# A change to a kernel

A Trainium2 kernel in raw Bass. Each change is traced through the code before it is run; then its result is given, and at the end why.

## The inputs

From the reference program:

~~~python
kernel_name = 'mk_xattn_ffn_d4_seqx_r8_b4a5d9'
~~~

The reference program's inputs, by name, type and shape:

~~~text
x: float32 [4, 256, 128]
ctx_1024: float32 [4, 64, 128]
mask_BxS2_bf1: bool [4, 64]
mask_Bx1xSxS2_ik1: int32 [4, 1, 256, 64]
mask_Bx1x1xS2_ik0: int32 [4, 1, 1, 64]
L0_xattn_Wq: float32 [128, 1024]
L0_xattn_Wk: float32 [128, 256]
L0_xattn_Wv: float32 [128, 256]
L0_xattn_Wo: float32 [1024, 128]
L0_xattn_rel_pos_bias: float32 [16, 384]
L0_ffn_gate_w: float32 [8, 128]
L0_ffn_w_gate: float32 [8, 64, 128]
L0_ffn_w_up: float32 [8, 64, 128]
L0_ffn_w_down: float32 [8, 128, 64]
L1_xattn_W_fc: float32 [128, 128]
L1_xattn_b_fc: float32 [128]
L1_ffn_Wg: float32 [128, 8]
L1_ffn_bg: float32 [8]
L1_ffn_W1: float32 [8, 128, 512]
L1_ffn_b1: float32 [8, 512]
L1_ffn_W2: float32 [8, 512, 128]
L1_ffn_b2: float32 [8, 128]
L2_xattn_Wq: float32 [128, 128]
L2_xattn_bq: float32 [128]
L2_xattn_Wk: float32 [128, 128]
L2_xattn_bk: float32 [128]
L2_xattn_Wv: float32 [128, 128]
L2_xattn_bv: float32 [128]
L2_xattn_Wo: float32 [128, 128]
L2_xattn_bo: float32 [128]
L2_ffn_ln_scale: float32 [128]
L2_ffn_ln_bias: float32 [128]
L2_ffn_attn_w: float32 [128, 128]
L2_ffn_attn_b: float32 [128]
L2_ffn_gate_w: float32 [8, 128]
L2_ffn_w1: float32 [8, 128, 512]
L2_ffn_b1: float32 [8, 512]
L2_ffn_w2: float32 [8, 512, 128]
L2_ffn_b2: float32 [8, 128]
L2_ffn_next_w: float32 [128, 128]
L2_ffn_next_b: float32 [128]
L3_xattn_Wq: float32 [128, 128]
L3_xattn_bq: float32 [128]
L3_xattn_Wk: float32 [128, 128]
L3_xattn_bk: float32 [128]
L3_xattn_Wv: float32 [128, 128]
L3_xattn_bv: float32 [128]
L3_xattn_Wo: float32 [128, 128]
L3_xattn_bo: float32 [128]
L3_ffn_Wr: float32 [128, 8]
L3_ffn_br: float32 [8]
L3_ffn_W1: float32 [8, 128, 256]
L3_ffn_b1: float32 [8, 256]
L3_ffn_W2: float32 [8, 256, 128]
L3_ffn_b2: float32 [8, 128]
~~~

## The kernel

This version passes the check below. Parts that the changes do not touch are left out, as marked.

~~~python
from contextlib import ExitStack
import numpy as np
import concourse.bass as bass
from concourse import mybir
F32 = mybir.dt.float32
I32 = mybir.dt.int32
U32 = mybir.dt.uint32
U8 = mybir.dt.uint8
ALU = mybir.AluOpType
ACT = mybir.ActivationFunctionType
X_AXIS = mybir.AxisListType.X
P = 128
B, SQ, D = 4, 256, 128
SK = 64
T = B * SQ // P
TPB = SQ // P
H = 16
D0, KV0 = 64, 4
DH = D // H
NPAIR = H // 2
E = 8
I0 = 64
HID = {3: 512, 5: 512, 7: 256}
EPS = 1e-5
FILL = -float(2.0 ** 100)
RSQRT_SEED = float(0x5F3759DF)
# ... lines 27 to 95 stand in the diff
    "xT": [("T", "xT", "act")], "query0": [("S", "query0", "dve")],
# ... lines 97 to 103 stand in the diff
    "next5": [("S", "next5", "act")], "back": [("T", "back", "dve")],
}
def jobs_of(stage, p, i):
    if stage == "values":
        return [("S" if p == 0 else "M", "values", "dve")]
    if stage == "outT":
# ... lines 110 to 115 left out
class Ring:
    def __init__(self, name, slots, filled, emptied):
        self.slots, self.filled, self.emptied = slots, filled, emptied
        self.number, self.turn = {}, []
        for stage, p, i in SCHEDULE:
# ... lines 121 to 124 left out
    def slot(self, *job):
        return self.slots[self.number[job] % len(self.slots)]
    def full(self, *job):
        return self.filled, self.number[job] + 1
    def read(self, *job):
        reader, n = self.turn[self.number[job]]
        return self.emptied[reader], n
# ... lines 132 to 136 left out
class Mark:
    def __init__(self, sem, keys):
        self.sem, self.nth = sem, {k: n + 1 for n, k in enumerate(keys)}
    def at(self, *key):
        return self.sem, self.nth[key]
# ... lines 142 to 149 left out
def build(nc, x, ctxT, ctx2, consts, cols, mats, rows, bias2, gbias, relpos, mask0, mask1, mask2,
          wq0, wk0, wk0r, wv0, wo0, wg0, wu0, wd0, w1_3, w2_3, w1_5, w2_5, w1_7, w2_7, out):
    with ExitStack() as ctx:
        def sb(name, shape, dt=F32):
            return ctx.enter_context(nc.sbuf_tensor(name, [P] + shape, dt))
        def sem(name):
            return ctx.enter_context(nc.semaphore(name))
        X = sb("X", [T, D])
# ... lines 158 to 161 left out
        BIAS2 = sb("BIAS2", [2, P])
        GB = sb("GB", [2, E])
        CTXT = sb("CTXT", [B, 2, SK])
# ... lines 165 to 174 left out
        XN = sb("XN", [T, D])
        XT = sb("XT", [T, P])
        QT = sb("QT", [2, P])
        SM = sb("SM", [3, H, SK])
        PT = sb("PT", [2, NPAIR, P])
        KBD = sb("KBD", [2, H, SK])
        VEX = sb("VEX", [2, NPAIR, VX])
        KT = sb("KT", [B, SK])
        WORK = sb("WORK", [8704])
# ... lines 184 to 209 stand in the diff
        def col(name, k=0):
            o = COLS[name] + k
            return COL[:, o:o + 1]
        def mat(name):
            return MAT[:, MATS.index(name), :]
        def row(name):
# ... lines 216 to 219 left out
        IDENT, ROW0 = const("ident"), const("row0")
# ... lines 221 to 236 left out
        VBD0 = TAB0[:, 6144:8192].rearrange("p (b g k) -> p b g k", b=B, g=KV0)
        W1_5 = TAB0[:, 0:4096].rearrange("p (e f) -> p e f", e=E)
        W2_5 = TAB0[:, 4096:8192].rearrange("p (e c n) -> p e c n", e=E, c=4)
        T1, T2 = WORK[:, 0:1024], WORK[:, 1024:2048]
        QR = WORK[:, 2048:4096].rearrange("p (r n) -> p r n", r=2)
        QT0 = WORK[:, 4096:5120].rearrange("p (c q) -> p c q", c=NPAIR)
# ... lines 243 to 249 stand in the diff
        HT5 = WORK[:, 5120:6144].rearrange("p (r c q) -> p r c q", r=2, c=4)
        XN2 = WORK[:, 6144:7168].rearrange("p (t n) -> p t n", t=T)
        GP, UP = (WORK[:, 8192:8704], W0[:, 2048:2560]), (HALF[:, 0, :], W0[:, 2560:3072])
        TH, AT = (HALF[:, 1, :], HALF[:, 2, :]), HALF[:, 3, :]
        psS = [ctx.enter_context(nc.psum_tensor(f"psS{k}", [P, 1024], F32)) for k in range(2)]
        psT = [ctx.enter_context(nc.psum_tensor(f"psT{k}", [P, 512], F32)) for k in range(2)]
        psM = [ctx.enter_context(nc.psum_tensor(f"psM{k}", [P, 512], F32)) for k in range(2)]
# ... lines 257 to 267 stand in the diff
        rotated = Mark(sem("rotated"), staged("query0"))
        relmasked = Mark(sem("relmasked"), staged("query0"))
        kbd_ready = Mark(sem("kbd_ready"), staged("keys"))
        vex_ready = Mark(sem("vex_ready"), [(p, b) for p, b in staged("context") if p == 2])
        keys0_ready = Mark(sem("keys0_ready"), staged("keys0"))
# ... lines 273 to 281 stand in the diff
        zeroed_values = sem("zeroed_values")
        fills = sem("fills")
        stored = sem("stored")
        act_chain = sem("act_chain")
        dve_chain = sem("dve_chain")
        pool_chain = sem("pool_chain")
# ... lines 288 to 301 left out
        loaded = {name: sem(f"loaded_{name}") for name, _, _ in loads}
# ... lines 303 to 322 left out
        def _(pe):
# ... lines 324 to 331 left out
            for stage, p, i in SCHEDULE:
# ... lines 333 to 437 left out
                elif stage == "project":
                    o = claim(M, "project", p, i)
                    if p == 0:
                        if i == 0:
                            load_wait("wo0")
                        pe.wait_ge(*TR.read("outT1", p, i))
                        for c in range(NPAIR):
                            last = mm(o[:, 0:D], OT0[:, c, :], WO0[:, c, :], start=(c == 0), stop=(c == NPAIR - 1))
                    else:
                        if p == 2 and i == 0:
                            load_wait("mats", "rows")
                        pe.wait_ge(*TR.read("outT0", p, i))
                        mm(o[:, 0:D], OT[:, i % 2, :], mat(f"w{p}"), start=True, stop=False)
                        last = mm(o[:, 0:D], ROW0, row(f"b{p}"), start=False, stop=True)
                    last.then_inc(M.filled, 1)
                elif stage == "keys" and p in (4, 6) and i == 0:
                    o = claim(M, "keys", p, i)
                    mm(o[:, 0:256], mat(f"k{p}"), CTXT[:, :, 0, :], start=True, stop=True).then_inc(M.filled, 1)
                elif stage == "context" and p in (4, 6):
                    o = claim(M, "ctxv", p, i)
                    mm(o[:, 0:D], CTXT[:, i, :, :].rearrange("p h k -> p (h k)"), mat(f"v{p}"),
                       start=True, stop=False)
                    mm(o[:, 0:D], ROW0, row(f"v{p}"), start=False, stop=True).then_inc(M.filled, 1)
                elif stage == "logits":
# ... lines 462 to 469 stand in the diff
                    o = claim(S, "hidden0", p, i)
                    for n, w in enumerate((WG0, WU0)):
                        last = mm(o[:, 512 * n:512 * n + 512], XT[:, i, :], w, start=True, stop=True)
                    last.then_inc(S.filled, 1)
                elif stage == "gatedT":
                    pe.wait_ge(*gated_ready.at(p, i))
                    o = claim(TR, "gatedT", p, i)
                    for c in range(4):
                        last = tr(o[:, c * P:c * P + P], TH[i % 2][:, c * P:c * P + P], IDENT)
                    last.then_inc(TR.filled, 1)
                elif stage == "down0":
                    if i == 0:
                        load_wait("wd0")
                    o = claim(M, "down0", p, i)
                    pe.wait_ge(*TR.read("gatedT", p, i))
                    for c in range(4):
                        last = mm(o[:, 0:D], AT[:, c * P:c * P + P], WD0[:, c, :], start=(c == 0), stop=(c == 3))
                    last.then_inc(M.filled, 1)
# ... lines 488 to 501 stand in the diff
                        load_wait(f"w1_{p}")
                    o = claim(S, "hidden", p, i)
                    if e == 0:
                        pe.wait_ge(*TR.read("xT", p, TPB * b + 1))
                    xt = XT[:, TPB * b:TPB * b + TPB, :]
                    w = W1_3 if p == 3 else W1_7
                    for c in range(HID[p] // P):
                        last = mm(o[:, 256 * c:256 * c + 256], w[:, e, c * P:c * P + P], xt, start=True, stop=True)
                    last.then_inc(S.filled, 1)
                elif stage == "expert":
                    b, e = i
                    if b == 0 and e == 0:
                        load_wait(f"w2_{p}")
                    o = claim(M, "expert", p, i)
                    pe.wait_ge(*S.read("hidden", p, i))
                    w = W2_3 if p == 3 else W2_7
# ... lines 518 to 524 stand in the diff
                    o = claim(M, "mix", p, i)
                    t = TPB * i
                    pe.wait_ge(*TR.read("xT", p, t + 1))
                    mm(o[:, 0:256], mat("attn"), XT[:, t:t + TPB, :], start=True, stop=False)
                    for j in range(TPB):
                        last = mm(o[:, j * P:j * P + P], XN[:, t + j, :], IDENT, start=False, stop=(j == 1))
                    last.then_inc(M.filled, 1)
                elif stage == "hidden5":
                    if i == 0:
                        load_wait("w1_5")
                        pe.wait_ge(*M.read("mix", p, B - 1))
                    o = claim(S, "hidden5", p, i)
                    xa = XAT.rearrange("p (m q) -> p m q", m=2)[:, :, 64 * i:64 * i + 64]
                    for c in range(4):
                        last = mm(o[:, c * P:c * P + P], W1_5[:, i, c * P:c * P + P], xa, start=True, stop=True)
                    last.then_inc(S.filled, 1)
                elif stage == "expert5":
# ... lines 542 to 544 left out
                    pe.wait_ge(*S.read("hidden5", p, i))
# ... lines 546 to 559 left out
        def _(act):
            def run(out_, in_, func, bias=0.0, scale=1.0):
                return nc.scalar.activation(out_, in_, func, bias=bias, scale=scale)
            for stage, p, i in SCHEDULE:
# ... lines 564 to 629 left out
                elif stage == "keys" and p in (4, 6) and i == 0:
# ... lines 631 to 635 left out
                    run(KT[:, :, :].rearrange("p b k -> p (b k)"), M.slot("keys", p, i)[:, 0:256],
                        ACT.Identity, bias=col(f"bk{p}")).then_inc(M.emptied["act"], 1)
                elif stage == "context":
                    b = i
                    if p == 2 and b == 0:
                        act.wait_ge(zeroed_values, 5)
                        act.wait_ge(loaded["ctx2"], 16)
                    if b >= 2 or p > 2:
                        q, c = (p, b - 2) if b >= 2 else (p - 2, b + 2)
                        act.wait_ge(*M.full("values", q, TPB * c + 1))
                    if p in (4, 6):
                        act.wait_ge(*M.full("ctxv", p, b))
                    for h in range(2):
                        half = slice(64 * h, 64 * h + 64)
                        src = CTX2[half, b, :] if p == 2 else M.slot("ctxv", p, b)[half, 0:D]
                        ins = run(diagonal(half, b % 2, DH * h, 2 * DH, DH),
                                  src.rearrange("p (c h d) -> p c h d", h=2, d=DH)[:, :, h, :], ACT.Copy)
                        if h == 0:
                            ins.then_inc(act_chain, 1)
                        elif p == 2:
                            ins.then_inc(vex_ready.sem, 1)
# ... lines 657 to 676 stand in the diff
                        act.wait_ge(*M.full("down0", p, i - 1))
                    run(AT, TR.slot("gatedT", p, i)[:, :], ACT.Copy).then_inc(TR.emptied["act"], 1)
                elif stage == "gateT":
                    act.wait_ge(*TR.full("gateT", p, i))
# ... lines 681 to 700 stand in the diff
                            ins.then_inc(act_chain, 1)
                    ins.then_inc(S.emptied["act"], 1)
                elif stage == "mix":
                    act.wait_ge(*M.full("mix", p, i))
                    run(XAT[:, 256 * i:256 * i + 256], M.slot("mix", p, i)[:, 0:256], ACT.Identity,
                        bias=col("attn_b")).then_inc(M.emptied["act"], 1)
                elif stage == "hidden5":
                    act.wait_ge(*S.full("hidden5", p, i))
                    if i >= 2:
                        act.wait_ge(*M.full("expert5", p, i - 2))
                    for c in range(4):
                        ins = run(HT5[:, i % 2, c, :], S.slot("hidden5", p, i)[:, c * P:c * P + P], ACT.Gelu,
                                  bias=col("b1_5", 4 * i + c))
                        if c < 3:
                            ins.then_inc(act_chain, 1)
                    ins.then_inc(S.emptied["act"], 1)
                elif stage == "expert5":
                    act.wait_ge(*M.full("expert5", p, i))
                    run(EOT.rearrange("p (m q) -> p m q", m=2)[:, :, 64 * i:64 * i + 64],
                        M.slot("expert5", p, i)[:, 0:P].rearrange("p (m q) -> p m q", m=2), ACT.Identity,
                        bias=col("b2_5", i)).then_inc(M.emptied["act"], 1)
                elif stage == "next5":
                    act.wait_ge(*S.full("next5", p, i))
                    run(YT[:, 512 * i:512 * i + 512], S.slot("next5", p, i)[:, 0:512], ACT.Gelu,
                        bias=col("next_b")).then_inc(S.emptied["act"], 1)
        @block.vector
# ... lines 727 to 821 stand in the diff
                        dve.wait_ge(loaded["consts"], 16)
                        dve.wait_ge(zeroed_tables, 2)
                    ps = S.slot("keys0", p, i)
                    step(v.tensor_tensor(K1.rearrange("p (b k) -> p b k", b=B),
                                         ps[:, 0:256].rearrange("p (b k) -> p b k", b=B), COSK, ALU.mult))
                    sure(v.tensor_tensor(K2.rearrange("p (b k) -> p b k", b=B),
                                         ps[:, 512:768].rearrange("p (b k) -> p b k", b=B), SINK, ALU.mult),
                         *S.read("keys0", p, i))
                    for h in range(2):
                        half = slice(64 * h, 64 * h + 64)
                        ins = v.tensor_tensor(KBD0[half, :, i, 64 * h:64 * h + 64],
# ... lines 833 to 837 left out
                    if i == KV0 - 1:
                        dve.wait_ge(loaded["mask0"], 16)
# ... lines 840 to 871 left out
                elif stage == "values":
                    k = i % 2
                    a = ATT.index(p) * T + i
                    if p == 0:
# ... lines 876 to 881 left out
                        ps = S.slot("values", p, i)[:, :].rearrange("p (h d) -> p h d", h=H)
# ... lines 883 to 885 left out
                    else:
                        dve.wait_ge(*M.full("values", p, i))
                        ps = M.slot("values", p, i)
# ... lines 889 to 895 left out
                elif stage == "project":
                    add_to_x(M, "project", p, i, i)
                    if p == 0 and i == 0:
                        dve.wait_ge(loaded["mask1"], 16)
                        dve.wait_ge(loaded["mask2"], 16)
                        step(v.tensor_scalar(FILL1, M1[:, :, :], 0.0, FILL, ALU.is_equal, ALU.mult))
# ... lines 902 to 938 stand in the diff
        @block.gpsimd
        def _(pool):
            g = nc.gpsimd
            def sure(ins, sem_, n):
                ins.then_inc(sem_, 1)
                pool.wait_ge(sem_, n)
            sure(g.memset(KBD0, 0.0), zeroed_tables, 1)
            sure(g.memset(VBD0, 0.0), zeroed_tables, 2)
            sure(g.memset(ROW[:, :, :], 0.0), zeroed_rows, 1)
            sure(g.memset(BIAS2[:, :, :], 0.0), zeroed_rows, 2)
            sure(g.memset(VEX[:, :, :, :], 0.0), zeroed_values, 1)
            for r in range(2):
# ... lines 951 to 958 stand in the diff
                        pool.wait_ge(fills, 1)
                    if i >= 2:
                        pool.wait_ge(*masked.at(p, i - 2))
                    sure(g.tensor_tensor(RELM[:, i % 2, :, :], REL[:, j, :, :],
                                         FILL0[:, b, :].unsqueeze(1).broadcast_to([P, H, SK]), ALU.add),
                         *relmasked.at(p, i))
                    pool.wait_ge(*S.read("query0", p, i))
# ... lines 966 to 968 left out
                elif stage == "keys":
                    b = i
                    if (p, b) == (2, 0):
                        pool.wait_ge(loaded["consts"], 16)
                        pool.wait_ge(loaded["ctxT"], 16)
                    if p > 2 and b == 0:
                        pool.wait_ge(*M.read("keys", p, 0))
                    if b >= 2 or p > 2:
                        q, c = (p, b - 2) if b >= 2 else (p - 2, b + 2)
                        pool.wait_ge(*S.full("scores", q, TPB * c + 1))
                    src = CTXT[:, b, 0, :] if p == 2 else KT[:, b, :]
                    sure(g.tensor_tensor(KBD[:, b % 2, :, :], src.unsqueeze(1).broadcast_to([P, H, SK]), HEADS,
                                         ALU.mult), *kbd_ready.at(p, b))
                elif stage == "scores":
                    a = ATT.index(p) * T + i
                    pool.wait_ge(*masked.at(p, i))
                    sure(g.tensor_tensor(SM[:, a % 3, :, :], SM[:, a % 3, :, :],
# ... lines 986 to 992 stand in the diff
    def put(name, a):
        o, n = CONSTS[name]
        c[:, o:o + n] = np.asarray(a, np.float32).reshape(P, n)
    put("ident", np.eye(P))
    row0 = np.zeros((P, P))
# ... lines 998 to 1000 left out
    put("iota", np.tile(np.arange(E), (P, 1)))
# ... lines 1002 to 1007 left out
    put("cosk", np.tile(cos[:SK].T, (2, 1)))
    put("sink", np.tile(sin[:SK].T, (2, 1)))
# ... lines 1010 to 1038 left out
    f["gbias"] = np.tile(np.stack([a["L1_ffn_bg"], a["L3_ffn_br"]])[None], (P, 1, 1))
# ... lines 1040 to 1061 left out
def kernel(**inputs):
# ... lines 1063 to 1067 left out
    for name in NAMES:
        v = laid[name]
        arrays[f"in_{name}"] = v
        args.append(nc.dram_tensor(f"in_{name}", v.shape, mybir.dt.from_np(v.dtype), kind="ExternalInput").ap())
    args.append(nc.dram_tensor("out_x", (P, T, D), F32, kind="ExternalOutput").ap())
# ... lines 1073 to 1075 left out
~~~

## The check

Each version is built for the chip and then run in the instruction-level simulator with its race detector on. The run must end, and the outputs must be finite and agree with the reference within bounds. A version can fail by a data race, a semaphore race, a deadlock, NaN or inf, wrong values, a read of memory that it has not written, or a refusal by the build. The simulator fills memory that was never written with NaN and refuses most reads of bytes that still belong to an earlier tile.

## Change 1, to the kernel above

~~~diff
--- before.py
+++ after.py
@@ -27,69 +27,79 @@
 VX = D + H
 ATT, FFN = (0, 2, 4, 6), (1, 3, 5, 7)
 START = {0: 0, 1: 8, 2: 16, 3: 24, 4: 32, 5: 40, 6: 54, 7: 62}
+PL = {("probsT", 0): 0, ("query0", 0): -2.9, ("queryT", 0): -1.8, ("values", 0): 0.3, ("exp", 0): -0.65,
+      ("outT", 0): 1.4, ("scores", 0): -1.5, ("xT", 0): -3.4, ("project", 0): 1.7, ("finish", 0): 1.8,
+      ("xT", 1): -2.8, ("logits", 1): -2.7, ("hidden0", 1): -0.7, ("tanh", 1): -0.65, ("gated", 1): 0.15,
+      ("gatedT", 1): 1.0, ("down0", 1): 1.45, ("finish", 1): 1.8,
+      "keys": -4.1, "context": -1.54, "norm": 0.05, "norm2": 0.3,
+      ("xT", 3): -2.8, ("logits", 3): -1.5, ("gateT", 3): 1, ("bias2", 3): 1.5,
+      ("xT", 5): -2.8, "mix": -2.75, "tail5": 8, "back": 1,
+      ("xT", 7): -2.8, ("logits", 7): -1.5, ("gateT", 7): 1, ("bias2", 7): 1.5}
+for p in (2, 4, 6):
+    PL.update({("probsT", p): 0, ("outT", p): 1.1, ("xT", p): -2.8, ("scores", p): -1.7, ("exp", p): -0.65,
+               ("values", p): 0.4, ("project", p): 1.6, ("finish", p): 1.7})
+    if p > 2:
+        PL["query", p] = -2.5
+LAG = 2
 def make_schedule():
     out = []
-    def put(p, slot, place, stage, index):
-        out.append((START[p] + slot, place, len(out), stage, p, index))
+    def put(p, time, stage, index):
+        out.append((START[p] + time, len(out), stage, p, index))
+    def finish(p, b, time):
+        put(p, time, "stats", b)
+        put(p, time + PL["norm"], "norm", b)
+        if p + 1 == 5:
+            put(p, time + PL["norm"] + 0.01, "stats2", b)
+            put(p, time + PL["norm"] + PL["norm2"], "norm2", b)
     for p in range(8):
         for t in range(T):
             odd = t % TPB == TPB - 1
             b = t // TPB
-            if p == 0:
-                for place, lead, stage in ((0, 0, "probsT"), (1, -3, "query0"), (2, -2, "queryT"), (3, 0, "values"),
-                                           (3.5, -1, "exp"), (4, 1, "outT"), (5, -2, "scores"), (6, -4, "xT"),
-                                           (7, 1, "project")):
-                    put(p, t + lead, place, stage, t)
+            if p in ATT:
+                for stage in ("probsT", "query0", "queryT", "values", "exp", "outT", "scores", "xT", "project", "query"):
+                    if (stage, p) in PL:
+                        put(p, t + PL[stage, p], stage, t)
+                if not odd and p > 0:
+                    put(p, t + PL["keys"], "keys", b)
+                    put(p, t + PL["context"], "context", b)
                 if odd:
-                    put(p, t + 1, 8, "norm", b)
-            elif p in ATT:
-                for place, lead, stage in ((0, 0, "probsT"), (1, 1, "outT"), (2, -3, "xT"), (3, -2, "scores"),
-                                           (3.5, -1, "exp"), (4, 0, "values"), (6, 1, "project")):
-                    put(p, t + lead, place, stage, t)
-                if p != 2:
-                    put(p, t - 3, 5, "query", t)
-                if not odd:
-                    put(p, t - 4, -1, "keys", b)
-                    put(p, t - 2, 4.6, "context", b)
+                    finish(p, b, t + PL["finish", p])
+            elif p == 1:
+                for stage in ("xT", "hidden0", "tanh", "gated", "gatedT", "down0"):
+                    put(p, t + PL[stage, p], stage, t)
                 if odd:
-                    put(p, t + 1, 7, "norm", b)
-            elif p == 1:
-                for place, lead, stage in ((2, -3, "xT"), (1, -2, "logits"), (3, -1, "hidden0"), (3.5, -1, "tanh"),
-                                           (1.5, 0, "gated"), (0, 1, "gatedT"), (4.5, 1, "down0")):
-                    put(p, t + lead, place, stage, t)
+                    put(p, t + PL["logits", p], "logits", b)
+                    finish(p, b, t + PL["finish", p])
+            elif p in (3, 7):
+                put(p, t + PL["xT", p], "xT", t)
                 if odd:
-                    put(p, t + 1, 7, "norm", b)
-            elif p in (3, 7):
-                for place, lead, stage in ((2, -3, "xT"), (1.2, -2, "logits"), (0.5, -1, "gateT"), (2.5, -1, "bias2")):
-                    put(p, t + lead, place, stage, t)
+                    put(p, t + PL["logits", p], "logits", b)
+                    for e in range(E):
+                        put(p, t + e / 4, "hidden", (b, e))
+                        put(p, t + (e + LAG) / 4 + 0.01, "expert", (b, e))
+                    put(p, t + PL["gateT", p], "gateT", b)
+                    put(p, t + PL["bias2", p], "bias2", b)
+                    if p == 3:
+                        finish(p, b, t + (E - 1 + LAG) / 4 + 0.02)
+            else:
+                put(p, t + PL["xT", p], "xT", t)
                 if odd:
-                    for e in range(E):
-                        put(p, t, 0.6, "hidden", (b, e))
-                        if e:
-                            put(p, t, 0.6, "expert", (b, e - 1))
-                    put(p, t, 0.6, "expert", (b, E - 1))
-                    if p == 3:
-                        put(p, t, 0.7, "norm", b)
-            else:
-                put(p, t - 3, 2, "xT", t)
+                    put(p, t + PL["mix"], "mix", b)
+                put(p, PL["tail5"] + 1.2 + t * PL["back"], "back", t)
                 if odd:
-                    put(p, t - 3, 2.5, "mix", b)
-                put(p, 9 + t, 2.5, "back", t)
-                if odd:
-                    put(p, 9 + t, 2.6, "norm", b)
+                    finish(p, b, PL["tail5"] + 1.21 + t * PL["back"])
         if p == 5:
             for e in range(E):
-                put(p, 8, 0, "hidden5", e)
-                if e:
-                    put(p, 8, 0, "expert5", e - 1)
-            put(p, 8, 0, "expert5", E - 1)
+                put(p, PL["tail5"] + e * 0.1, "hidden5", e)
+                put(p, PL["tail5"] + e * 0.1 + 0.15, "expert5", e)
             for m in range(2):
-                put(p, 8, 1, "next5", m)
-    for b, slot in ((2, -2), (3, 0)):
-        out.append((slot, 8, len(out), "norm", -1, b))
+                put(p, PL["tail5"] + 1 + 0.1 * m, "next5", m)
+    for b, time in ((2, -2), (3, 0)):
+        out.append((time + 0.8, len(out), "stats", -1, b))
+        out.append((time + 0.85, len(out), "norm", -1, b))
     first = [("keys0", 0, g) for g in range(KV0)] + [("values0", 0, b) for b in range(B)]
-    return [("norm", -1, b) for b in range(TPB)] + first + \
-        [x[3:] for x in sorted(out)]
+    return [("stats", -1, 0), ("stats", -1, 1), ("norm", -1, 0), ("norm", -1, 1)] + first + \
+        [x[2:] for x in sorted(out)]
 SCHEDULE = make_schedule()
 JOBS = {
     "keys0": [("S", "keys0", "dve")], "values0": [("M", "values0", "act")],
@@ -97,7 +107,7 @@
     "queryT": [("T", "queryT0", "act"), ("T", "queryT1", "act")], "query": [("M", "query", "act")],
     "scores": [("S", "scores", "dve")], "probsT": [("T", "probsT0", "act"), ("T", "probsT1", "act")],
     "project": [("M", "project", "dve")], "logits": [("M", "logits", "dve")],
-    "hidden0": [("S", "hidden0", "dve")], "gatedT": [("T", "gatedT", "act")], "down0": [("M", "down0", "dve")],
+    "hidden0": [("S", "hidden0", "late")], "gatedT": [("T", "gatedT", "act")], "down0": [("M", "down0", "dve")],
     "gateT": [("T", "gateT", "act")], "bias2": [("M", "bias2", "dve")],
     "hidden": [("S", "hidden", "act")], "expert": [("M", "expert", "dve")],
     "mix": [("M", "mix", "act")], "hidden5": [("S", "hidden5", "act")], "expert5": [("M", "expert5", "act")],
@@ -184,26 +194,26 @@
         HALF = sb("HALF", [4, 512])
         AO = sb("AO", [2, D])
         OT = sb("OT", [2, P])
-        GATE = sb("GATE", [4, P])
-        GT = sb("GT", [2, P])
-        ST = sb("ST", [2, 6])
-        MV = sb("MV", [2, 2])
-        VAR = sb("VAR", [2])
-        SHIFT = sb("SHIFT", [2], I32)
-        RS = sb("RS", [2])
-        SQ2 = sb("SQ2", [2])
-        HV = sb("HV", [2])
+        GATE = sb("GATE", [2, TPB, P])
+        GSCALE = sb("GSCALE", [2, TPB])
+        GT = sb("GT", [2, TPB, P])
+        ST = sb("ST", [TPB, 6])
+        MV = sb("MV", [3, TPB, 2])
+        VAR = sb("VAR", [TPB])
+        RS = sb("RS", [3, TPB])
+        SQ2 = sb("SQ2", [TPB])
+        HV = sb("HV", [TPB])
         MX = sb("MX", [3, H])
         SUM = sb("SUM", [2, H])
         RCP = sb("RCP", [2, H])
-        LG = sb("LG", [2, E])
-        TOP = sb("TOP", [2, E])
-        IDX = sb("IDX", [2, E], U32)
-        IDF = sb("IDF", [2, E])
-        HOT = sb("HOT", [2, 2, E])
-        GV = sb("GV", [2, 8])
-        GE = sb("GE", [2, E])
-        GE2 = sb("GE2", [2, E])
+        LG = sb("LG", [TPB, E])
+        TOP = sb("TOP", [TPB, E])
+        IDX = sb("IDX", [TPB, E], U32)
+        IDF = sb("IDF", [TPB, E])
+        HOT = sb("HOT", [2, TPB, E])
+        GV = sb("GV", [8, TPB])
+        GE = sb("GE", [TPB, E])
+        GE2 = sb("GE2", [TPB, E])
         def const(name):
             o, n = CONSTS[name]
             return CST[:, o:o + n]
@@ -243,7 +253,7 @@
         AO0 = WORK[:, 5120:7168].rearrange("p (r n) -> p r n", r=2)
         OT0 = WORK[:, 7168:8192].rearrange("p (c q) -> p c q", c=NPAIR)
         K1, K2 = WORK[:, 8192:8448], WORK[:, 8448:8704]
-        HT = WORK[:, 0:2048].rearrange("p (r c q) -> p r c q", r=2, c=4)
+        HT = WORK[:, 0:3072].rearrange("p (r c q) -> p r c q", r=3, c=4)
         XAT = WORK[:, 2048:3072]
         EOT = WORK[:, 3072:4096]
         YT = WORK[:, 4096:5120]
@@ -257,11 +267,14 @@
         rings = {}
         for name, slots in (("S", psS), ("T", psT), ("M", psM)):
             rings[name] = Ring(name, slots, sem(f"filled_{name}"),
-                               {"act": sem(f"emptied_{name}_by_act"), "dve": sem(f"emptied_{name}_by_dve")})
+                               {who: sem(f"emptied_{name}_by_{who}") for who in ("act", "dve", "late")})
         S, TR, M = rings["S"], rings["T"], rings["M"]
         def staged(*names):
             return [(p, i) for s, p, i in SCHEDULE if s in names]
-        normed = Mark(sem("normed"), [(p + 1, b) for p, b in staged("norm")])
+        normed = Mark(sem("normed"), [(p + 1, b) for s, p, b in SCHEDULE if s == ("norm2" if p == 4 else "norm")])
+        variances = [(s, p, b) for s, p, b in SCHEDULE if s in ("stats", "stats2")]
+        varied = Mark(sem("varied"), variances)
+        scaled = Mark(sem("scaled"), variances)
         masked = Mark(sem("masked"), staged("scores"))
         shifted = Mark(sem("shifted"), staged("scores"))
         exped = Mark(sem("exped"), staged("exp"))
@@ -273,9 +286,7 @@
         gate_top = Mark(sem("gate_top"), staged("logits"))
         gate_exp = Mark(sem("gate_exp"), staged("logits"))
         gate_ready = Mark(sem("gate_ready"), staged("logits"))
-        hid0_ready = Mark(sem("hid0_ready"), staged("hidden0"))
         tanh_ready = Mark(sem("tanh_ready"), staged("tanh"))
-        half_ready = Mark(sem("half_ready"), staged("gated"))
         gated_ready = Mark(sem("gated_ready"), staged("gated"))
         zeroed_tables = sem("zeroed_tables")
         zeroed_rows = sem("zeroed_rows")
@@ -462,8 +473,10 @@
                     if p == 1 and i == 0:
                         load_wait("mats")
                     o = claim(M, "logits", p, i)
-                    pe.wait_ge(*TR.read("xT", p, i))
-                    mm(o[:, 0:P], XT[:, i, :], mat(f"gate{p}"), start=True, stop=True).then_inc(M.filled, 1)
+                    pe.wait_ge(*TR.read("xT", p, TPB * i + 1))
+                    for j in range(TPB):
+                        last = mm(o[:, j * P:j * P + P], XT[:, TPB * i + j, :], mat(f"gate{p}"), start=True, stop=True)
+                    last.then_inc(M.filled, 1)
                 elif stage == "hidden0":
                     if i == 0:
                         load_wait("wg0", "wu0")
@@ -488,14 +501,18 @@
                 elif stage == "gateT":
                     pe.wait_ge(*gate_ready.at(p, i))
                     o = claim(TR, "gateT", p, i)
-                    tr(o[:, 0:P], GATE[:, i % 4, :], IDENT).then_inc(TR.filled, 1)
+                    for j in range(TPB):
+                        last = tr(o[:, j * P:j * P + P], GATE[:, i % 2, j, :], IDENT)
+                    last.then_inc(TR.filled, 1)
                 elif stage == "bias2":
                     if i == 0:
                         load_wait("bias2")
                     o = claim(M, "bias2", p, i)
                     pe.wait_ge(*TR.read("gateT", p, i))
-                    mm(o[:, 0:D], GT[:, i % 2, :], BIAS2[:, (3, 7).index(p), :], start=True, stop=True)\
-                        .then_inc(M.filled, 1)
+                    for j in range(TPB):
+                        last = mm(o[:, j * D:j * D + D], GT[:, i % 2, j, :], BIAS2[:, (3, 7).index(p), :],
+                                  start=True, stop=True)
+                    last.then_inc(M.filled, 1)
                 elif stage == "hidden":
                     b, e = i
                     if b == 0 and e == 0:
@@ -518,7 +535,7 @@
                     nc_ = HID[p] // P
                     for j in range(TPB):
                         for c in range(nc_):
-                            last = mm(o[:, j * D:j * D + D], HT[:, e % 2, c, j * P:j * P + P], w[:, e, c, :],
+                            last = mm(o[:, j * D:j * D + D], HT[:, (b * E + e) % 3, c, j * P:j * P + P], w[:, e, c, :],
                                       start=(c == 0), stop=(c == nc_ - 1))
                     last.then_inc(M.filled, 1)
                 elif stage == "mix":
@@ -657,20 +674,22 @@
                         else:
                             ins.then_inc(M.emptied["act"], 1)
                 elif stage == "logits":
-                    k = i % 2
                     act.wait_ge(*gate_top.at(p, i))
                     if p == 1:
-                        ins = run(GV[:, k, 1:2], GV[:, k, 0:1], ACT.Tanh, scale=0.5)
+                        ins = run(GV[:, 1, :], TOP[:, :, 0], ACT.Tanh, scale=0.5)
                     elif p == 3:
-                        ins = run(GE[:, k, :], LG[:, k, :], ACT.Tanh, scale=0.5)
+                        ins = run(GE[:, :, :], LG[:, :, :], ACT.Tanh, scale=0.5)
                     else:
-                        ins = run(GV[:, k, 1:2], GV[:, k, 0:1], ACT.Exp)
+                        ins = run(GV[:, 1, :], GV[:, 0, :], ACT.Exp)
                     ins.then_inc(gate_exp.sem, 1)
                 elif stage == "tanh":
-                    act.wait_ge(*hid0_ready.at(p, i))
+                    b, j = i // TPB, i % TPB
+                    act.wait_ge(*S.full("hidden0", p, i))
+                    act.wait_ge(*gate_ready.at(p, b))
                     if i >= 2:
                         act.wait_ge(*TR.full("gatedT", p, i - 2))
-                    run(TH[i % 2], GP[i % 2], ACT.Tanh, scale=0.5).then_inc(tanh_ready.sem, 1)
+                    run(TH[i % 2], S.slot("hidden0", p, i)[:, 0:512], ACT.Tanh,
+                        scale=GSCALE[:, b % 2, j:j + 1]).then_inc(tanh_ready.sem, 1)
                 elif stage == "gatedT":
                     act.wait_ge(*TR.full("gatedT", p, i))
                     if i > 0:
@@ -681,20 +700,21 @@
                     if i >= 2:
                         act.wait_ge(*M.full("bias2", p, i - 2))
                     elif p == 7:
-                        act.wait_ge(*M.full("bias2", 3, T - 2 + i))
-                    run(GT[:, i % 2, :], TR.slot("gateT", p, i)[:, 0:P], ACT.Copy).then_inc(TR.emptied["act"], 1)
+                        act.wait_ge(*M.full("bias2", 3, B - 2 + i))
+                    run(GT[:, i % 2, :, :].rearrange("p j q -> p (j q)"), TR.slot("gateT", p, i)[:, 0:TPB * P],
+                        ACT.Copy).then_inc(TR.emptied["act"], 1)
                 elif stage == "hidden":
                     b, e = i
                     if (p, b, e) == (3, 0, 0):
                         act.wait_ge(loaded["cols"], 16)
                     act.wait_ge(*S.full("hidden", p, i))
-                    if b > 0 or e >= 2:
-                        n = b * E + e - 2
+                    if b > 0 or e >= 3:
+                        n = b * E + e - 3
                         act.wait_ge(*M.full("expert", p, (n // E, n % E)))
                     elif p == 3:
                         act.wait_ge(*M.full("project", 0, T - 1))
                     for c in range(HID[p] // P):
-                        ins = run(HT[:, e % 2, c, :], S.slot("hidden", p, i)[:, 256 * c:256 * c + 256],
+                        ins = run(HT[:, (b * E + e) % 3, c, :], S.slot("hidden", p, i)[:, 256 * c:256 * c + 256],
                                   ACT.Silu if p == 3 else ACT.Relu,
                                   bias=col(f"b1_{p}", e * (HID[p] // P) + c))
                         if c < HID[p] // P - 1:
@@ -727,95 +747,105 @@
         def _(dve):
             v = nc.vector
             steps = [0]
-            def step(ins):
+            def mark(ins):
                 steps[0] += 1
                 ins.then_inc(dve_chain, 1)
+            def settle():
                 dve.wait_ge(dve_chain, steps[0])
+            def step(ins):
+                mark(ins)
+                settle()
             def sure(ins, sem_, n):
                 ins.then_inc(sem_, 1)
                 dve.wait_ge(sem_, n)
-            def rsqrt_of_variance():
-                step(v.tensor_scalar(VAR[:, :], MV[:, :, 1], EPS, None, ALU.add))
-                step(v.tensor_scalar(SHIFT[:, :], VAR[:, :].bitcast(I32), 1, None, ALU.logical_shift_right))
-                step(v.tensor_scalar(RS[:, :].bitcast(I32), SHIFT[:, :], -1.0, RSQRT_SEED, ALU.mult, ALU.add))
-                for _ in range(3):
-                    step(v.tensor_tensor(SQ2[:, :], RS[:, :], RS[:, :], ALU.mult))
-                    step(v.scalar_tensor_tensor(HV[:, :], SQ2[:, :], -0.5, VAR[:, :], ALU.mult, ALU.mult))
-                    step(v.scalar_tensor_tensor(RS[:, :], HV[:, :], 1.5, RS[:, :], ALU.add, ALU.mult))
-            def normalise(src, dst, t0):
+            def gate(p, b):
+                dve.wait_ge(*M.full("logits", p, b))
+                ps = M.slot("logits", p, b)[:, 0:TPB * P].rearrange("p (j n) -> p j n", j=TPB)[:, :, 0:E]
+                if p == 1:
+                    sure(v.tensor_copy(LG[:, :, :], ps), *M.read("logits", p, b))
+                else:
+                    if b == 0:
+                        dve.wait_ge(loaded["gbias"], 16)
+                    bias = GB[:, (3, 7).index(p), :].unsqueeze(1).broadcast_to([P, TPB, E])
+                    sure(v.tensor_tensor(LG[:, :, :], ps, bias, ALU.add), *M.read("logits", p, b))
                 for j in range(TPB):
-                    step(v.bn_stats(ST[:, j, :], src(t0 + j)))
-                    step(v.bn_aggr(MV[:, j, :], ST[:, j, :]))
-                rsqrt_of_variance()
+                    mark(v.max(TOP[:, j, :], LG[:, j, :]))
+                settle()
                 for j in range(TPB):
-                    ins = v.tensor_scalar(dst(t0 + j), src(t0 + j), MV[:, j, 0:1], RS[:, j:j + 1],
-                                          ALU.subtract, ALU.mult)
-                    if j < TPB - 1:
-                        step(ins)
-                return ins
-            def gate(p, i):
-                k, k4 = i % 2, i % 4
-                ps = M.slot("logits", p, i)[:, 0:E]
-                dve.wait_ge(*M.full("logits", p, i))
+                    mark(v.max_index(IDX[:, j, :], TOP[:, j, :], LG[:, j, :]))
+                settle()
+                if p == 3:
+                    sure(v.tensor_tensor(LG[:, :, :], LG[:, :, :], TOP[:, :, 0:1].broadcast_to([P, TPB, E]),
+                                         ALU.subtract), *gate_top.at(p, b))
+                elif p == 7:
+                    sure(v.tensor_tensor(GV[:, 0, :], TOP[:, :, 1], TOP[:, :, 0], ALU.subtract), *gate_top.at(p, b))
                 if p == 1:
-                    sure(v.tensor_copy(LG[:, k, :], ps), *M.read("logits", p, i))
+                    sure(v.tensor_copy(IDF[:, :, :], IDX[:, :, :]), *gate_top.at(p, b))
                 else:
-                    if i == 0:
-                        dve.wait_ge(loaded["gbias"], 16)
-                    sure(v.tensor_tensor(LG[:, k, :], ps, GB[:, (3, 7).index(p), :], ALU.add),
-                         *M.read("logits", p, i))
-                step(v.max(TOP[:, k, :], LG[:, k, :]))
-                step(v.max_index(IDX[:, k, :], TOP[:, k, :], LG[:, k, :]))
-                step(v.tensor_copy(IDF[:, k, :], IDX[:, k, :]))
+                    step(v.tensor_copy(IDF[:, :, :], IDX[:, :, :]))
                 for n in range(2 if p == 7 else 1):
-                    step(v.tensor_scalar(HOT[:, k, n, :], const("iota"), IDF[:, k, n:n + 1], None, ALU.is_equal))
+                    mark(v.tensor_tensor(HOT[:, n, :, :], const("iota").unsqueeze(1).broadcast_to([P, TPB, E]),
+                                         IDF[:, :, n:n + 1].broadcast_to([P, TPB, E]), ALU.is_equal))
+                settle()
+                dve.wait_ge(*gate_exp.at(p, b))
+                if b >= 2 and p > 1:
+                    dve.wait_ge(*TR.full("gateT", p, b - 2))
+                out_ = GATE[:, b % 2, :, 0:E]
+                def wide(k):
+                    return GV[:, k, :].unsqueeze(2).broadcast_to([P, TPB, E])
                 if p == 1:
-                    sure(v.tensor_copy(GV[:, k, 0:1], TOP[:, k, 0:1]), *gate_top.at(p, i))
-                    dve.wait_ge(*gate_exp.at(p, i))
-                    step(v.tensor_scalar(GV[:, k, 2:3], GV[:, k, 1:2], 1.0, 0.5, ALU.add, ALU.mult))
-                    step(v.tensor_scalar(GATE[:, k4, 0:E], HOT[:, k, 0, :], GV[:, k, 2:3], None, ALU.mult))
-                    sure(v.tensor_scalar(GATE[:, k4, E:2 * E], HOT[:, k, 0, :], GV[:, k, 2:3], 0.5,
-                                         ALU.mult, ALU.mult), *gate_ready.at(p, i))
+                    if b >= 2:
+                        dve.wait_ge(*tanh_ready.at(p, TPB * (b - 2) + 1))
+                    step(v.tensor_scalar(GSCALE[:, b % 2, :], GV[:, 1, :], 1.0, 0.25, ALU.add, ALU.mult))
+                    step(v.scalar_tensor_tensor(GV[:, 2, :], GSCALE[:, b % 2, :], 2.0, GSCALE[:, b % 2, :],
+                                                ALU.mult, ALU.mult))
+                    sure(v.tensor_tensor(out_, HOT[:, 0, :, :], wide(2), ALU.mult), *gate_ready.at(p, b))
                 elif p == 3:
-                    sure(v.tensor_scalar(LG[:, k, :], LG[:, k, :], TOP[:, k, 0:1], None, ALU.subtract),
-                         *gate_top.at(p, i))
-                    dve.wait_ge(*gate_exp.at(p, i))
-                    step(v.tensor_scalar(GE2[:, k, :], GE[:, k, :], -1.0, 1.0, ALU.mult, ALU.add))
-                    step(v.reciprocal(GE2[:, k, :], GE2[:, k, :]))
-                    step(v.scalar_tensor_tensor(GE[:, k, :], GE[:, k, :], 1.0, GE2[:, k, :], ALU.add, ALU.mult))
-                    step(v.tensor_reduce(GV[:, k, 0:1], GE[:, k, :], X_AXIS, ALU.add))
-                    step(v.reciprocal(GV[:, k, 1:2], GV[:, k, 0:1]))
-                    if i >= 4:
-                        dve.wait_ge(*TR.full("gateT", p, i - 4))
-                    sure(v.tensor_scalar(GATE[:, k4, 0:E], HOT[:, k, 0, :], GV[:, k, 1:2], None, ALU.mult),
-                         *gate_ready.at(p, i))
+                    step(v.tensor_scalar(GE2[:, :, :], GE[:, :, :], -1.0, 1.0, ALU.mult, ALU.add))
+                    step(v.reciprocal(GE2[:, :, :], GE2[:, :, :]))
+                    step(v.scalar_tensor_tensor(GE[:, :, :], GE[:, :, :], 1.0, GE2[:, :, :], ALU.add, ALU.mult))
+                    step(v.tensor_reduce(GV[:, 0, :], GE[:, :, :], X_AXIS, ALU.add))
+                    step(v.reciprocal(GV[:, 1, :], GV[:, 0, :]))
+                    sure(v.tensor_tensor(out_, HOT[:, 0, :, :], wide(1), ALU.mult), *gate_ready.at(p, b))
                 else:
-                    sure(v.tensor_tensor(GV[:, k, 0:1], TOP[:, k, 1:2], TOP[:, k, 0:1], ALU.subtract),
-                         *gate_top.at(p, i))
-                    dve.wait_ge(*gate_exp.at(p, i))
-                    step(v.tensor_scalar(GV[:, k, 2:3], GV[:, k, 1:2], 1.0, None, ALU.add))
-                    step(v.reciprocal(GV[:, k, 3:4], GV[:, k, 2:3]))
-                    step(v.tensor_tensor(GV[:, k, 4:5], GV[:, k, 1:2], GV[:, k, 3:4], ALU.mult))
-                    step(v.tensor_scalar(GE[:, k, :], HOT[:, k, 0, :], GV[:, k, 3:4], None, ALU.mult))
-                    if i >= 4:
-                        dve.wait_ge(*TR.full("gateT", p, i - 4))
-                    sure(v.scalar_tensor_tensor(GATE[:, k4, 0:E], HOT[:, k, 1, :], GV[:, k, 4:5], GE[:, k, :],
-                                                ALU.mult, ALU.add), *gate_ready.at(p, i))
+                    step(v.tensor_scalar(GV[:, 2, :], GV[:, 1, :], 1.0, None, ALU.add))
+                    step(v.reciprocal(GV[:, 3, :], GV[:, 2, :]))
+                    mark(v.tensor_tensor(GE[:, :, :], HOT[:, 0, :, :], wide(3), ALU.mult))
+                    step(v.tensor_tensor(GV[:, 4, :], GV[:, 1, :], GV[:, 3, :], ALU.mult))
+                    step(v.tensor_tensor(GE2[:, :, :], HOT[:, 1, :, :], wide(4), ALU.mult))
+                    sure(v.tensor_tensor(out_, GE2[:, :, :], GE[:, :, :], ALU.add), *gate_ready.at(p, b))
             def add_to_x(ring, job, p, i, t):
                 dve.wait_ge(*ring.full(job, p, i))
                 sure(v.tensor_tensor(X[:, t, :], ring.slot(job, p, i)[:, 0:D], X[:, t, :], ALU.add),
                      *ring.read(job, p, i))
-            step(v.memset(GATE[:, :, :], 0.0))
+            step(v.memset(GATE[:, :, :, :], 0.0))
             for stage, p, i in SCHEDULE:
-                if stage == "norm":
-                    t0 = TPB * i
+                if stage in ("stats", "stats2"):
+                    n = variances.index((stage, p, i))
                     if p == -1:
                         dve.wait_ge(loaded["x01" if i < 2 else "x23"], 16)
-                    ins = normalise(lambda t: X[:, t, :], lambda t: XN[:, t, :], t0)
-                    if p + 1 == 5:
-                        step(ins)
-                        ins = normalise(lambda t: XN[:, t, :], lambda t: XN2[:, t, :], t0)
-                    sure(ins, *normed.at(p + 1, i))
+                    src = X if stage == "stats" else XN
+                    for j in range(TPB):
+                        mark(v.bn_stats(ST[:, j, :], src[:, TPB * i + j, :]))
+                    settle()
+                    for j in range(TPB - 1):
+                        mark(v.bn_aggr(MV[:, n % 3, j, :], ST[:, j, :]))
+                    sure(v.bn_aggr(MV[:, n % 3, TPB - 1, :], ST[:, TPB - 1, :]), *varied.at(stage, p, i))
+                elif stage in ("norm", "norm2"):
+                    stats = "stats" if stage == "norm" else "stats2"
+                    n = variances.index((stats, p, i)) % 3
+                    src, dst = (X, XN) if stage == "norm" else (XN, XN2)
+                    dve.wait_ge(*scaled.at(stats, p, i))
+                    for j in range(TPB):
+                        t = TPB * i + j
+                        ins = v.tensor_scalar(dst[:, t, :], src[:, t, :], MV[:, n, j, 0:1], RS[:, n, j:j + 1],
+                                              ALU.subtract, ALU.mult)
+                        if j < TPB - 1 or (p == 4 and stage == "norm"):
+                            mark(ins)
+                    if p == 4 and stage == "norm":
+                        settle()
+                    else:
+                        sure(ins, *normed.at(p + 1, i))
                 elif stage == "keys0":
                     dve.wait_ge(*S.full("keys0", p, i))
                     if i == 0:
@@ -902,37 +932,34 @@
                         step(v.tensor_scalar(FILL2, M2[:, :, :], 0.0, FILL, ALU.is_equal, ALU.mult))
                 elif stage == "logits":
                     gate(p, i)
-                elif stage == "hidden0":
-                    dve.wait_ge(*gate_ready.at(p, i))
+                elif stage == "tanh":
+                    b, j = i // TPB, i % TPB
                     dve.wait_ge(*S.full("hidden0", p, i))
                     if i >= 2:
                         dve.wait_ge(*gated_ready.at(p, i - 2))
-                    ps = S.slot("hidden0", p, i)
-                    for n, (dst, g) in enumerate(((GP[i % 2], GATE[:, i % 4, 0:E]), (UP[i % 2], GATE[:, i % 4, E:2 * E]))):
-                        ins = v.tensor_tensor(dst.rearrange("p (e f) -> p e f", e=E),
-                                              ps[:, 512 * n:512 * n + 512].rearrange("p (e f) -> p e f", e=E),
-                                              g.unsqueeze(2).broadcast_to([P, E, I0]), ALU.mult)
-                        if n == 0:
-                            sure(ins, *hid0_ready.at(p, i))
-                    sure(ins, *S.read("hidden0", p, i))
+                    step(v.tensor_tensor(UP[i % 2].rearrange("p (e f) -> p e f", e=E),
+                                         S.slot("hidden0", p, i)[:, 512:1024].rearrange("p (e f) -> p e f", e=E),
+                                         GATE[:, b % 2, j, 0:E].unsqueeze(2).broadcast_to([P, E, I0]), ALU.mult))
                 elif stage == "gated":
                     dve.wait_ge(*tanh_ready.at(p, i))
-                    sure(v.scalar_tensor_tensor(GP[i % 2], TH[i % 2], 1.0, GP[i % 2], ALU.add, ALU.mult), *half_ready.at(p, i))
+                    sure(v.scalar_tensor_tensor(GP[i % 2], TH[i % 2], 1.0, S.slot("hidden0", p, i)[:, 0:512],
+                                                ALU.add, ALU.mult), *S.read("hidden0", p, i))
                 elif stage == "down0":
                     add_to_x(M, "down0", p, i, i)
-                    if i == T - 1:
-                        step(v.memset(GATE[:, :, E:2 * E], 0.0))
                 elif stage == "bias2":
-                    add_to_x(M, "bias2", p, i, i)
+                    dve.wait_ge(*M.full("bias2", p, i))
+                    both = X[:, TPB * i:TPB * i + TPB, :]
+                    sure(v.tensor_tensor(both, M.slot("bias2", p, i)[:, 0:TPB * D].rearrange("p (j d) -> p j d", j=TPB),
+                                         both, ALU.add), *M.read("bias2", p, i))
                 elif stage == "expert":
                     b, e = i
                     dve.wait_ge(*M.full("expert", p, i))
                     for j in range(TPB):
                         t = TPB * b + j
                         ins = v.scalar_tensor_tensor(X[:, t, :], M.slot("expert", p, i)[:, j * D:j * D + D],
-                                                     GATE[:, t % 4, e:e + 1], X[:, t, :], ALU.mult, ALU.add)
+                                                     GATE[:, b % 2, j, e:e + 1], X[:, t, :], ALU.mult, ALU.add)
                         if j < TPB - 1:
-                            step(ins)
+                            mark(ins)
                     sure(ins, *M.read("expert", p, i))
                 elif stage == "back":
                     add_to_x(TR, "back", p, i, i)
@@ -951,8 +978,25 @@
                 for h in range(2):
                     sure(g.memset(diagonal(slice(64 * h, 64 * h + 64), r, D + h, 2, 1), 1.0),
                          zeroed_values, 2 + 2 * r + h)
+            newton = [0]
+            def chain(ins):
+                newton[0] += 1
+                sure(ins, pool_chain, newton[0])
             for stage, p, i in SCHEDULE:
-                if stage == "query0":
+                if stage in ("stats", "stats2"):
+                    n = variances.index((stage, p, i)) % 3
+                    rs = RS[:, n, :]
+                    pool.wait_ge(*varied.at(stage, p, i))
+                    chain(g.tensor_scalar(VAR[:, :], MV[:, n, :, 1], EPS, None, ALU.add))
+                    chain(g.tensor_scalar(rs.bitcast(I32), VAR[:, :].bitcast(I32), -0.5, RSQRT_SEED, ALU.mult, ALU.add))
+                    for k in range(3):
+                        chain(g.tensor_tensor(SQ2[:, :], rs, rs, ALU.mult))
+                        chain(g.scalar_tensor_tensor(HV[:, :], SQ2[:, :], -0.5, VAR[:, :], ALU.mult, ALU.mult))
+                        ins = g.scalar_tensor_tensor(rs, HV[:, :], 1.5, rs, ALU.add, ALU.mult)
+                        if k < 2:
+                            chain(ins)
+                    sure(ins, *scaled.at(stage, p, i))
+                elif stage == "query0":
                     b, j = i // TPB, i % TPB
                     if i == 0:
                         pool.wait_ge(loaded["rel"], 16)
@@ -986,7 +1030,7 @@
                                          MX[:, a % 3, :].unsqueeze(2).broadcast_to([P, H, SK]), ALU.subtract),
                          *shifted.at(p, i))
                 elif stage == "gated":
-                    pool.wait_ge(*half_ready.at(p, i))
+                    pool.wait_ge(*S.read("hidden0", p, i))
                     sure(g.tensor_tensor(TH[i % 2], GP[i % 2], UP[i % 2], ALU.mult), *gated_ready.at(p, i))
 def _constants():
     c = np.zeros((P, NCONST), np.float32)
~~~

### Trace

1. The hunks in order.
   - `PL` and `make_schedule`: fractional times, new stages `stats`/`stats2`/`norm2`. For p = 1, 3, 7 `logits` is per pair b; `gateT` and `bias2` are per pair for p = 3, 7.
   - `JOBS`: `hidden0` gets reader `"late"`.
   - Buffers: `GATE [2,TPB,P]`, `GSCALE`, `GT [2,TPB,P]`, `MV`/`RS` with three slots, gate buffers of one slot.
   - `HT`: WORK 0:3072, three slots.
   - Rings gain semaphores `late`; marks `varied` and `scaled` come, `hid0_ready` and `half_ready` go.
   - PE: paired logits, gateT, bias2; `HT` index mod 3.
   - ACT: tanh reads PSUM with scale `GSCALE`.
   - DVE: `mark`/`settle`, new gate, stats, norm, tanh, gated.
   - Pool: Newton rsqrt.

2. Can the new order deadlock? PE, ACT, DVE and Pool each walk `SCHEDULE`, so a wait among them is safe if its producer is an earlier entry, or the same entry with acyclic waits.
   - `xT` needs norm. Phase 1, pair b: xT at 5.2+2b, norm at 2.85+2b. Phase 2: 13.2 against 10.85. Phase 3: 21.2 against 18.75. Phase 4: 29.2 against 27.32. Phase 5: 37.2 against norm2 at 35.05. Phase 6: 51.2 against 50.26. Phase 7: 59.2 against 56.75. Phase 0: pair 2 needs 0.6, has -1.15; pair 3 needs 2.6, has 0.85.
   - `keys` at 2b-4.1 waits scores 2b-3, at 2b-4.7. `context` at 2b-1.54 waits values 2b-3, at 2b-2.6.
   - `hidden5` e waits expert5 e-2, at 0.1e-0.05 against 0.1e.

   All producers come earlier.

3. Does the S ring jam now that `hidden0` is released only at `gated`? Two slots. hidden0 i at i-0.7 needs gated i-2 at i-1.85. At the phase seam, hidden0 7 and scores(2,0) both come near 14.3; whichever goes first, the second needs the slot of hidden0 6, released at 14.15. scores(2,1) at 15.3 can need hidden0 7, released at gated 7, 15.15. The release is `*S.read("hidden0", p, i)` in `sure`, so it increments the `late` semaphore in the same order as the jobs. A separate counter is needed because DVE may release scores(2,0) before gated 7, and it has one. The `turn` bookkeeping is left out; the printed `read` indexes `self.emptied[reader]`, and that dictionary holds `late`.

4. PSUM conflict in `tanh`? ACT reads slot columns 0:512, one bank; DVE reads 512:1024, the next. DVE's later read of 0:512 in `gated` follows `dve.wait_ge(*tanh_ready.at(p, i))`. The Trainium skill's PSUM page forbids two engines in one bank and quadrant at once; here the banks differ or a semaphore orders them. PE refills only after `late`, which follows both DVE reads and ACT's read.

5. Are TH, GP, UP reused safely? TH i: ACT waits `TR.full("gatedT", p, i - 2)`, scheduled i-1 against i-0.65. UP i: DVE waits `gated_ready.at(p, i - 2)`, whose Pool instruction also read GP. Pool's in-place TH write waits on the release after DVE's TH read. UP is complete by `step`.

6. Is the new formula equal? With s = sigmoid(top): `GSCALE` = (tanh(top/2)+1)/4 = s/2. TH = tanh(s·g/2). `GV` 2 = 2·(s/2)² = s²/2. The product (TH+1)·g·u·s²/2·hot equals the old (TH+1)·s·g·(s/2)·u on the chosen expert and zero elsewhere. Same value.

7. Gate buffers with one slot: can ACT still read LG, TOP or GV when the next gate writes? Each gate waits `gate_exp` before it ends. `GSCALE[b % 2]`: b = 2 waits tanh 1, scheduled 0.35 against 2.3. `GATE[b % 2]` in phase 3: experts of b-2 end at t-1.74 on DVE, the gate comes at t-1.5, and PE's gateT b-2 is waited for. Columns 8 to 127 keep the zeros of `step(v.memset(GATE[:, :, :, :], 0.0))`, and no gate writes them. `GT` waits bias2 i-2, and phase 7 waits `B - 2 + i` of phase 3.

8. HT slot 2 is WORK 2048:3072, which is also XAT and part of QR. QR's last PE read precedes the phase 0 projects that ACT waits for. XAT is written in phase 5 after `M.full("mix")`, behind every phase 3 expert on PE. Phase 7 writes slot 2 after `S.full("hidden", 7, ..)`, behind PE's hidden5 reads of XAT. Slot reuse: n = b·8+e waits expert n-3. For n = 3, expert 0 is at t+0.51 and hidden 3 at t+0.75. For (1,0), n-3 = 5 lies at t0+1.76 and hidden at t0+2. PE uses the same `(b * E + e) % 3`.

9. MV and RS by n % 3: first trips are stats 0, stats 1, norm 0, norm 1 (slots 0, 1), then slot 2 at -1.2 with norm at -1.15. Slot 0 returns at 0.8, long after norm 0. In phase 4 stats, norm, stats2, norm2 lie at +0, 0.05, 0.06, 0.35, and pairs are 2 apart. Pool writes RS n only after `varied`, which DVE issues after norm n-3 has finished. `normed` counts norm2 only for p = 4; that branch's norm ends with `settle()`, so it does not touch the semaphore. ST is settled before aggregation.

10. The `mark` without `settle` in expert: the next expert reads X of j = 0 after waiting only on the j = 1 increment. The same-engine hazard of the VectorE page is that of an op directly following its writer with no semaphore or intervening op. Here j = 1 stands between and its completion is awaited; the queue is strict FIFO. All experts and bias2 precede finish: 2.26 and 1.5 against 2.27.

11. Pool rsqrt: are the operands legal? MV, VAR, RS, SQ2, HV are SBUF; no PSUM. Each step goes through `chain`, which increments and waits `pool_chain` at 1, 2, and so on; the third Newton update goes to `scaled`. Other printed Pool code increments other semaphores. The seed computes -0.5·bits + 0x5F3759DF in fp32, positive for ordinary variances; rounding near 2^30 costs at most tens of units in the integer, and three iterations absorb it. The Trainium skill does not say whether Pool takes `scalar_tensor_tensor`; that is an open legality risk, without evidence against it.

12. Paired PSUM outputs: logits 256 columns, gateT 256, bias2 256, each within a 512-column bank; each start/stop group closes before the next opens, so a cleared bit harms nothing.

13. Weighing: no order, slot or value fault was found. The riskiest new access is the late read of the hidden0 bank by `gated`, closed by `*S.read("hidden0", p, i)` on its own semaphore. What remains is the Pool instruction form and unprinted load waits. The forecast is a pass.

Verdict before the run: it passes the check (chance of passing: 77 in 100).

### Result

The version was refused by the build.

~~~text
ValueError: I-5718: Engine Pool is invalid for TensorScalarPtr instruction. Must be DVE. A scalar_tensor_tensor runs only on the Vector engine (DVE), and the compiler refuses the program. Use nc.vector.scalar_tensor_tensor
  line 1117, in kernel: build(nc, *args)
  line 966, in build: @block.gpsimd
  line 994, in _: chain(g.scalar_tensor_tensor(HV[:, :], SQ2[:, :], -0.5, VAR[:, :], ALU.mult, ALU.mult))
~~~

## Trying a fix

Step 11 left this open as a legality risk. Line 994, the `HV` update in the Pool Newton loop, is refused because `scalar_tensor_tensor` runs only on DVE; the `rs` update two lines below has the same form. Both need Pool's `tensor_tensor` and `tensor_scalar`, so that the chain stays off DVE.

~~~diff
--- before.py
+++ after.py
@@ -992,6 +992,7 @@
                     for k in range(3):
                         chain(g.tensor_tensor(SQ2[:, :], rs, rs, ALU.mult))
-                        chain(g.scalar_tensor_tensor(HV[:, :], SQ2[:, :], -0.5, VAR[:, :], ALU.mult, ALU.mult))
-                        ins = g.scalar_tensor_tensor(rs, HV[:, :], 1.5, rs, ALU.add, ALU.mult)
+                        chain(g.tensor_tensor(HV[:, :], SQ2[:, :], VAR[:, :], ALU.mult))
+                        chain(g.tensor_scalar(HV[:, :], HV[:, :], -0.5, 1.5, ALU.mult, ALU.add))
+                        ins = g.tensor_tensor(rs, HV[:, :], rs, ALU.mult)
                         if k < 2:
                             chain(ins)
~~~

The three instructions compute rs·(1.5 - 0.5·VAR·rs²), as before, in forms that Pool already passed in the lines above 994. `chain` counts the extra instruction itself, and the last product still goes to `scaled`. The refusal came before any simulation, so it may hide a race, for example around the unsettled `mark` calls or the left-out uses of the rings and of `pool_chain`. Those orders looked sound in the trace, so a pass is likelier than not. Chance of passing: 77 in 100.

The patched version passed the check.

The run confirms that the patched version builds and passes the check; it was not run on a chip. The patch cures the fault for the check, keeps the Newton chain on Pool, and gives up only the fused form: each round has one instruction and one `chain` wait more. The cause puts the `rs` update "two lines below"; it is the next line, 995.

## Why change 1 failed

The rule comes from the message: a `scalar_tensor_tensor` runs only on the Vector engine. The passing kernel kept to it by computing the rsqrt there, in `rsqrt_of_variance`, with `v.scalar_tensor_tensor`. The change carried the form over to `g = nc.gpsimd`. The refusal stops at the first such instruction of the Pool block, so the following `ins = g.scalar_tensor_tensor(...)`, under the same rule, was not reached.

On a chip. The build refuses this version, so no program exists and nothing reaches a chip.

The trace in hindsight. Step 11 stood on the faulty lines and left the question open. It checked that the operands are in SBUF, counted the semaphores and tested the seed, then called the instruction form "an open legality risk, without evidence against it". The lack of a known rule was not evidence that the form is legal, yet step 13 forecast a pass over it.

The diff held a warning. The removed `rsqrt_of_variance` and every other printed `scalar_tensor_tensor` are on `v`, while the passing kernel's printed Pool work is `memset` and `g.tensor_tensor`. The change was the first printed use of the form on Pool. That pattern does not prove the rule, but it left the form without support from any printed line of the passing kernel. `g.tensor_scalar` was as new there, and the patched version shows that it is accepted.

Step 13 also ranked the late `hidden0` read as the riskiest new access, above this one. Step 12's list of paired outputs is sound for the banks.

To carry over. When a change moves a chain of instructions from the Vector engine to Pool, check each instruction form for legality on Pool, not only its memory and semaphores; `scalar_tensor_tensor` is refused there, while the repair's `tensor_tensor` and `tensor_scalar` were accepted.
